# A change to a kernel

A Trainium2 kernel in raw Bass. Each change is traced through the code before it is run; then its result is given, and at the end why.

## The inputs

The reference program's inputs, by name, type and shape:

~~~text
x: float32 [4, 512, 256]
ctx_1024: float32 [4, 512, 256]
L0_attn_W_in: float32 [1024, 256]
L0_attn_conv_w: float32 [512, 4]
L0_attn_conv_b: float32 [512]
L0_attn_W_xproj: float32 [33, 512]
L0_attn_A_log: float32 [16]
L0_attn_D_param: float32 [512]
L0_attn_W_out: float32 [256, 512]
L0_xattn_ig_kernel: float32 [768, 4]
L0_xattn_ig_bias: float32 [4]
L0_xattn_fg_kernel: float32 [768, 4]
L0_xattn_fg_bias: float32 [4]
L0_xattn_outnorm_weight: float32 [4, 64]
L0_ffn_gate_w: float32 [256, 8]
L0_ffn_w1: float32 [8, 256, 1024]
L0_ffn_w2: float32 [8, 1024, 256]
L0_ffn_w3: float32 [8, 256, 1024]
~~~

## The kernel

This version passes the check below. Parts that the changes do not touch are left out, as marked.

~~~python
from contextlib import ExitStack
import concourse.bass as bass
from concourse import mybir
F32 = mybir.dt.float32
F32R = mybir.dt.float32r
BF16 = mybir.dt.bfloat16
I32 = mybir.dt.int32
ALU = mybir.AluOpType
ACT = mybir.ActivationFunctionType
AX_X = mybir.AxisListType.X
RMAX = bass.bass_isa.ReduceOp.max
P = 128
B, S, D = 4, 512, 256
T = B * S
NQ = S // P
NT = T // P
# ... lines 17 to 30 left out
REGION = T + P
ROW = D + 4
WCOLS = 2 * KD * F + (F // P) * D
SURE = 2 * T // P // 2
# ... lines 35 to 55 left out
def decoder_kernel(nc, x, xT, ctx, ctxT, w_inT, conv_w, conv_b, w_xT, a_log, d_param, w_outT, gate_k, gate_b,
                   outnorm, router_w, w_exp, out):
    slots = nc.dram_tensor("slots", [(E * REGION) + P, ROW], F32).ap()
    total = nc.dram_tensor("total", [T + P, D], F32).ap()
    yscan = nc.dram_tensor("scan_out", [P, B, NJ, S], F32).ap()
    coef = nc.dram_tensor("scan_coef", [S, 3 * B * NS], F32).ap()
    with ExitStack() as stack:
# ... lines 63 to 67 left out
        xcol = sb("xcol", KD * T)[:, :].rearrange("p (k t) -> p k t", k=KD)
        n1, n2, n3, n4 = KD * 2 * DI + 4 * 516 + 2 * S, NT * H * DV + KD * T, NJ * T, 3 * WCOLS
# ... lines 70 to 113 left out
        assert at[0] <= NT * H * DV + KD * T, at
        at = [0]
        vaug = carve(region2, at, (NT, H, DV))
        ctxc = carve(region2, at, (KD, T))
        at = [0]
        xc = carve(region3, at, (NJ, T))
# ... lines 120 to 126 left out
        tot_at = NJ * T - 2 * NQ * H * DV
# ... lines 128 to 130 left out
        zs = carve(region4, at, (NJ, T))
# ... lines 132 to 143 left out
        def wslot(off):
            return bigr[:, bass.ds(off, 2 * WCOLS)]
# ... lines 146 to 150 left out
        yout = carve(region1, at, (2, D))
# ... lines 152 to 157 left out
        assert at[0] <= NJ * T, at
# ... lines 159 to 242 left out
        assert at[0] <= KD * T
# ... lines 244 to 273 left out
        rid = sb("rid", 2, I32)
# ... lines 275 to 387 left out
        fb_dma, fb_step, fb_gate, fb_out = (sem(f"fallback_{n}") for n in ("dma", "step", "gate", "out"))
# ... lines 389 to 415 left out
        def bc(ap, axis, shape):
            return ap.unsqueeze(axis).to_broadcast(shape)
# ... lines 418 to 428 left out
        def _(sp):
# ... lines 430 to 454 left out
            sp.dma_start(total[T:T + P, :], padrow[:, 0:D]).then_inc(total_set, 16)
# ... lines 456 to 469 left out
            def residual(u):
                first, n = UNITS[u]
                sp.wait_ge(x2_done, u + 1)
                sp.dma_start(total[first * P:(first + n) * P, :].rearrange("(i p) d -> p i d", p=P),
                             xtok[:, first:first + n, 0:D]).then_inc(total_set, 16)
            sp.dma_start(wstage, w_exp[0]).then_inc(w_loaded, 16)
            for u in range(2):
                residual(u)
            sp.wait_ge(w_ready, 1)
            sp.dma_start(wstage, w_exp[1]).then_inc(w_loaded, 16)
            for u in range(2, len(UNITS)):
                residual(u)
            sp.wait_ge(scattered, 16 * 2 * EARLY)
            sp.dma_start(fxg, slots[0:P, :]).then_inc(first_loaded, 16)
            sp.wait_ge(scattered, 16 * 2 * LEAD)
            sp.dma_start(xg[:, 0], slots[P:2 * P, :]).then_inc(xg_loaded[0], 16)
            sp.wait_ge(tables_done, 1)
            npair = sp.value_load(tab_n[0:1, 0:1], min_val=SURE, max_val=NB // 2)
            slot = sp.value_load(tab_slot[0:1, 1:2], min_val=0, max_val=E * REGION)
            sp.wait_ge(last_scattered, 16 * 2 * (NT - LEAD))
            sp.dma_start(xg[:, 1], slots[bass.ds(slot, P), :]).then_inc(xg_loaded[1], 16)
            sp.wait_ge(events_done, 1)
            events = sp.value_load(tab_n[0:1, 2:3], min_val=2, max_val=E)
            def regroup(g, s):
                if not isinstance(g, int) or g >= 2:
                    sp.wait_ge(turned, 2 * g - 2)
                    sp.sem_inc(sp_gate, 1)
                sp.wait_ge(mid_done, 2 * g + 2)
                for c in range(NC):
                    sp.dma_start(hgrp[CH * c:CH * (c + 1), s].rearrange("p a q r -> p (a q r)"),
                                 hmid[:, s, c].rearrange("p q r -> p (q r)")).then_inc(grouped[s], 16)
            def expert_of(n):
                return sp.value_load(tab_ev[0:1, bass.ds(n, 1)], min_val=0, max_val=E - 1)
            def load_up(e, half):
                part = slice(half * UP_PART, (half + 1) * UP_PART)
                sp.dma_start(wstage[:, part], w_exp[bass.ds(e, 1)].squeeze(0)[:, part]).then_inc(w_up_loaded, 16)
            def load_down(e):
                sp.dma_start(wstage[:, ACT_PART:], w_exp[bass.ds(e, 1)].squeeze(0)[:, ACT_PART:]).then_inc(w_down_loaded, 16)
            def event_of(g):
                return sp.value_load(tab_event[0:1, bass.ds(g, 1)], min_val=1, max_val=E - 1)
            def load_ahead(g):
                begun = sp.value_load(tab_load[0:1, bass.ds(g, 1)], min_val=0, max_val=7)
                far = not isinstance(g, int) or g > 3
                with sp.If(begun > 0):
                    for n in range(2 if far else 1):
                        with sp.If((begun & (1 << n)) > 0):
                            event = event_of(g - (n + 1))
                            e = expert_of(event + 2)
                            sp.wait_ge(w_low_up, 2 * event + n)
                            load_up(e, n)
                    if far:
                        with sp.If((begun & 4) > 0):
                            event = event_of(g - 3)
                            e = expert_of(event + 2)
                            sp.wait_ge(w_ready, event + 2)
                            load_down(e)
            sp.wait_ge(y_sent[1], 16)
            regroup(0, 0)
            regroup(1, 1)
            with sp.If(events > 2):
                sp.wait_ge(w_ready, 2)
                e = expert_of(2)
                for half in range(2):
                    load_up(e, half)
            regroup(2, 0)
            with sp.If(events > 2):
                load_down(expert_of(2))
            load_ahead(2)
            def pair(p):
                regroup(2 * p - 1, 1)
                load_ahead(2 * p - 1)
                regroup(2 * p, 0)
                load_ahead(2 * p)
            all_pairs(sp, pair)
            for s in range(2):
                for landed, count in ((xg_loaded[s], 16 * npair + 16), (y_sent[s], 16 * npair + 16 * s)):
                    sp.wait_ge(landed, count)
                    sp.sem_inc(sp_gate, 1)
            def rows_of(t, u):
                first, n = ENDS[u]
                return t[first * P:(first + n) * P, :].rearrange("(i p) d -> p i d", p=P)
# ... lines 551 to 556 stand in the diff
        def scan_step_by_step(pool):
            n = [0]
            def link(ins):
                n[0] += 1
                ins.then_inc(fb_step, 1)
                pool.wait_ge(fb_step, n[0])
            dst = coef.rearrange("(q p) (w b n) -> w b p q n", p=P, w=3, b=B)
            for w, src in enumerate((abar[:, :, 0:NS], bbar, xdbl[:, :, NS:2 * NS])):
                for b in range(B):
                    pool.dma_start(dst[w, b], src.rearrange("p (q b) n -> p b q n", b=B)[:, b]).then_inc(fb_dma, 16)
            pool.wait_ge(fb_dma, 16 * 3 * B)
            for item in ("gcT", "lbT", "rbT", ("laT", 0), ("laT", 1), ("raT", 0), ("raT", 1)):
                wait_drained(pool, item)
            for q in range(NQ - 1):
                wait_filled(pool, ("S", q))
            for b in range(B):
                wait_filled(pool, ("M1", b))
                wait_filled(pool, ("M2", b))
            pool.wait_ge(hst_done, 1)
            link(pool.memset(fb_h, 0.0))
            per = 4
            base = n[0]
            ops = 9
            with pool.Fori(0, S // per) as it:
                pool.dma_start(fb_c, coef.rearrange("(c s) w -> c (s w)", s=per)[bass.ds(it, 1), :]
                               .squeeze(0).partition_broadcast(P)).then_inc(fb_dma, 16)
                pool.wait_ge(fb_dma, 16 * 3 * B + 16 * (it + 1))
                for s in range(per):
                    done = [it * (per * ops) + (base + s * ops)]
                    def step(ins):
                        done[0] = done[0] + 1
                        ins.then_inc(fb_step, 1)
                        pool.wait_ge(fb_step, done[0])
                    c = fb_c[:, s * 3 * B * NS:(s + 1) * 3 * B * NS].rearrange("p (w b n) -> p w b n", w=3, b=B)
                    full = [P, B, NJ, NS]
                    xs = xc.rearrange("p j (b t) -> p b j t", b=B)[:, :, :, bass.ds(it * per + s, 1)].to_broadcast(full)
                    step(pool.tensor_tensor(fb_h, fb_h, bc(c[:, 0], 2, full), ALU.mult))
                    step(pool.tensor_tensor(fb_t, xs, bc(c[:, 1], 2, full), ALU.mult))
                    step(pool.tensor_tensor(fb_h, fb_h, fb_t, ALU.add))
                    pool.sem_inc(fb_gate, 1)
                    step(pool.tensor_scalar(fb_h, fb_h, CLIP, -CLIP, ALU.min, ALU.max))
                    step(pool.tensor_tensor(fb_t, fb_h, bc(c[:, 2], 2, full), ALU.mult))
                    for w in (8, 4):
                        step(pool.tensor_tensor(fb_t[:, :, :, 0:w], fb_t[:, :, :, 0:w], fb_t[:, :, :, w:2 * w], ALU.add))
                    step(pool.tensor_tensor(fb_t[:, :, :, 0:2], fb_t[:, :, :, 0:2], fb_t[:, :, :, 2:4], ALU.add))
                    step(pool.tensor_tensor(fb_y[:, :, :, s:s + 1], fb_t[:, :, :, 0:1], fb_t[:, :, :, 1:2], ALU.add))
                pool.sem_inc(fb_gate, 1)
                pool.dma_start(yscan.rearrange("p b j t -> p (b j) t")[:, :, bass.ds(it * per, per)],
                               fb_y.rearrange("p b j t -> p (b j) t")).then_inc(fb_out, 16)
                pool.wait_ge(fb_out, 16 * (it + 1))
            pool.dma_start(yx[:, 0:B, :], yscan.rearrange("p b j t -> p b (j t)")).then_inc(fb_out, 16)
            pool.wait_ge(fb_out, 16 * (S // per + 1))
        @block.gpsimd
        def _(pool):
            count = [0]
            def link(ins):
                count[0] += 1
                ins.then_inc(pool_step, 1)
                pool.wait_ge(pool_step, count[0])
            def keep(ap, pattern, base, cm, op=ALU.is_ge, fill=0.0, out=None):
                link(pool.affine_select(out=out if out is not None else ap, in_=ap, pattern=pattern, compare_op=op,
                                        fill=fill, base=base, channel_multiplier=cm))
            link(pool.memset(ident[:, :], 0.0))
            keep(ident[:, :], [[-1, P]], 0, 1, ALU.not_equal, 1.0)
            link(pool.memset(wxT[:, :, NX:], 0.0))
            link(pool.tensor_tensor(twofold, ident[:, 0:NX], ident[:, P // 2:P // 2 + NX], ALU.add))
            link(pool.memset(ones[:, :], 1.0))
            keep(ones[:, :], [[1, P]], 0, -1, out=tri[:, :])
            keep(tri[:, :].rearrange("p (c t) -> p c t", t=CH), [[-CH, NC], [0, CH]], 0, 1,
                 out=tri32[:, :].rearrange("p (c t) -> p c t", t=CH))
            keep(ones[:, :], [[-1, P]], -1, 1, out=behind)
            keep(behind.rearrange("p (c t) -> p c t", t=CH), [[CH, NC], [0, CH]], CH - 1, -1,
                 out=rest[:, :].rearrange("p (c t) -> p c t", t=CH))
            for r in range(NC - 1):
                keep(tri[:, :], [[0, P]], -CH * (r + 1), 1, out=since[:, r * P:(r + 1) * P])
            keep(ones[:, 0:NC - 1], [[-CH, NC - 1]], 0, 1, out=mask_la[:, :])
            keep(mask_la[:, :], [[CH, NC - 1]], CH - 1, -1)
            keep(ones[:, 0:NC - 1], [[-CH, NC - 1]], -CH, 1, out=mask_ra[:, :])
            link(pool.memset(ones16[:, :], 1.0))
            keep(ones16[:, :], [[1, P]], 0, -1, ALU.is_gt, out=before16[:, :])
# ... lines 637 to 647 left out
            link(pool.iota(padrow[:, D:D + 1], [[0, 1]], base=T, channel_multiplier=1, allow_small_or_imprecise_dtypes=True))
# ... lines 649 to 695 left out
            def scatter(tiles, g):
# ... lines 697 to 701 left out
                for i in tiles:
                    for k in range(2):
                        pool.indirect_dma_start(
                            out=slots, out_offset=bass.IndirectOffsetOnAxis(ap=pos[:, k, i:i + 1], axis=0),
                            in_=xtok[:, i, :], in_offset=None).then_inc(scattered if i < LEAD else last_scattered, 16)
            def low_weights(first, n):
                for k in range(first, first + n):
                    part = slice(k * WPART, (k + 1) * WPART)
                    pool.tensor_tensor(lo_of(slot_at[0])[:, part], wstage[:, part], hi_of(slot_at[0]).bitcast(F32)[:, part],
                                       ALU.subtract).then_inc(w_lo, 1)
            pool.wait_ge(w_hi, 1)
            low_weights(0, WPARTS)
            pool.wait_ge(w_lo, WPARTS)
            pool.sem_inc(w_ready, 1)
            rsqrt(NQ * H)
            head_weights(0)
            rsqrt(NQ)
            rsqrt(NQ * H)
            head_weights(1)
            rsqrt(NQ)
            scatter(range(0, 2), 0)
            rsqrt(NQ * H)
            scatter(range(2, 3), 0)
            head_weights(2)
            scatter(range(3, 4), 0)
            rsqrt(NQ)
            scatter(range(NQ, NQ + 2), 1)
            late = UNITS[B - 1][1]
            rsqrt(late * H)
            rsqrt((NQ - late) * H, late * H)
            scatter(range(NQ + 2, 2 * NQ), 1)
            rsqrt(late)
            rsqrt(NQ - late, late)
            scatter(range(2 * NQ, 3 * NQ), 2)
            scatter(range(3 * NQ, NT), 3)
            pool.wait_ge(total_set, 16 * (1 + len(UNITS)))
            wait_drained(pool, "fy")
            pool.indirect_dma_start(out=total, out_offset=bass.IndirectOffsetOnAxis(ap=frid[:, 0:1], axis=0),
                                    in_=fyout, in_offset=None, compute_op=ALU.add).then_inc(y_sent[1], 16)
            pool.wait_ge(w_hi, 2)
            pool.wait_ge(events_done, 1)
            for n in range(LO_PARTS):
                part = slice(n * WCOLS // LO_PARTS, (n + 1) * WCOLS // LO_PARTS)
                pool.tensor_tensor(lo_of(slot_at[1])[:, part], wstage[:, part], hi_of(slot_at[1]).bitcast(F32)[:, part],
                                   ALU.subtract).then_inc(w_lo, 1)
            pool.wait_ge(w_lo, WPARTS + LO_PARTS)
            e = pool.value_load(tab_ev[0:1, 1:2], min_val=1, max_val=E - 1)
            with pool.If(e > 1):
                pool.dma_start(wstage, w_exp[bass.ds(e, 1)].squeeze(0)).then_inc(w_again, 16)
                pool.wait_ge(w_again, 16)
                pool.tensor_tensor(hi_of(slot_at[1]), wstage, bc(zero[:, 0], 1, [P, WCOLS]), ALU.add).then_inc(w_step, 1)
                pool.wait_ge(w_step, 1)
                pool.tensor_tensor(lo_of(slot_at[1]), wstage, hi_of(slot_at[1]).bitcast(F32), ALU.subtract).then_inc(w_step, 1)
                pool.wait_ge(w_step, 2)
            pool.sem_inc(w_low_up, 1)
            pool.sem_inc(w_ready, 1)
            def event_of(g):
                return pool.value_load(tab_event[0:1, bass.ds(g, 1)], min_val=1, max_val=E - 1)
            def next_off(g):
                return pool.value_load(tab_noff[0:1, bass.ds(g, 1)], min_val=0, max_val=max(slot_at))
            def low_up(g):
                event, off = event_of(g), next_off(g)
                pool.wait_ge(w_hi, event + 2)
                pool.sem_inc(pool_gate, 1)
                for half in range(2):
                    part = slice(half * UP_PART, (half + 1) * UP_PART)
                    pool.tensor_tensor(lo_of(off)[:, part], wstage[:, part], hi_of(off).bitcast(F32)[:, part],
                                       ALU.subtract).then_inc(w_low_up, 1)
            def split_down(g):
                event, off = event_of(g), next_off(g)
                pool.wait_ge(w_low_up, 2 * event + 1)
                pool.wait_ge(w_down_loaded, 16 * event)
                pool.wait_ge(down_done, 2 * g)
                pool.sem_inc(pool_gate, 1)
                pool.tensor_tensor(hi_of(off)[:, ACT_PART:], wstage[:, ACT_PART:], bc(zero[:, 0], 1, [P, WCOLS - ACT_PART]),
                                   ALU.add).then_inc(w_rest, 1)
                pool.wait_ge(w_rest, event)
                pool.sem_inc(pool_gate, 1)
                pool.tensor_tensor(lo_of(off)[:, ACT_PART:], wstage[:, ACT_PART:], hi_of(off).bitcast(F32)[:, ACT_PART:],
                                   ALU.subtract).then_inc(w_ready, 1)
            def send_block(g, s):
                pool.wait_ge(y_sent[1 - s], 8 * (g + s) if s else 8 * g + 16)
                pool.wait_ge(yout_done, g + 1)
# ... lines 785 to 790 stand in the diff
                for s in range(2):
                    g = 2 * p + s
                    if isinstance(g, int) and g == 0:
                        continue
                    if not isinstance(g, int) or g >= 2:
                        send_block(g - 2, s)
                        with pool.If(begins(g - 1)):
                            split_down(g - 1)
                    with pool.If(begins(g)):
                        low_up(g)
            pair(0)
            pair(1)
            all_pairs(pool, pair)
# ... lines 804 to 809 stand in the diff
        def _(act):
            def conv_in(n):
                j = n % NJ
                wait_filled(act, ("xp", n))
                if n == 0:
                    act.wait_ge(ld_taps, 16 * 2)
                if n >= CBUFS:
                    act.wait_ge(xc_done, n - CBUFS + 1)
                act.activation(cbuf[:, n % CBUFS], ps(("xp", n))[:, :], ACT.Identity, bias=convb[:, j:j + 1],
                               scale=convw[:, j, TAPS - 1:TAPS]).then_inc(tap_done, 1)
            def gate_in(n):
                b, j = divmod(n, NJ)
                wait_filled(act, ("z", n))
                drain(("z", n), act.activation(zs[:, j, b * S:(b + 1) * S], ps(("z", n))[:, :], ACT.Silu))
            def conv_out(n):
                b, j = divmod(n, NJ)
                act.wait_ge(conv_done, n + 1)
                act.activation(xc[:, j, b * S:(b + 1) * S], cbuf[:, n % CBUFS], ACT.Silu).then_inc(xc_done, 1)
            def input_sums(b):
                wait_filled(act, ("xdT", b))
                if b:
                    wait_filled(act, ("xd", b - 1))
                drain(("xdT", b), act.copy(xdT, ps(("xdT", b))[:, :]))
            def by_tokens(b):
                for q in range(NQ):
                    i = NQ * b + q
                    wait_filled(act, ("xt", i))
                    drain(("xt", i), act.copy(xct(b, q), ps(("xt", i))[:, :]))
            for n in range(B * NJ):
                if n % NJ == 2 and n > NJ:
                    input_sums(n // NJ - 1)
                    by_tokens(n // NJ - 1)
                conv_in(n)
                if n < GATES_LAST:
                    gate_in(n)
                if n:
                    conv_out(n - 1)
            for n in range(GATES_LAST, B * NJ):
                gate_in(n)
                if n == GATES_LAST + 1:
                    conv_out(B * NJ - 1)
            input_sums(B - 1)
            act.wait_ge(ld_small, 16 * 6)
            act.activation(aneg, alog[:, :], ACT.Exp).then_inc(exp_done, 1)
            act.wait_ge(vmin_done, 1)
            act.activation(expv, horner, ACT.Exp).then_inc(exp_done, 1)
            by_tokens(B - 1)
            act.wait_ge(dtA_done, 1)
            act.activation(abar[:, :, 0:NS], dtA[:, :, 0:NS], ACT.Exp).then_inc(exp_done, 1)
            def cum(item, h):
                return ps(item)[:, h * 256:(h + 1) * 256].rearrange("p (i n) -> p i n", n=NS)
            wait_filled(act, "cumB")
            act.activation(ediff[:, 0:2], ps("cumB")[:, :].rearrange("p (r i n) -> p r i n", r=2, n=NS),
                           ACT.Exp).then_inc(cumexp_done, 1)
            wait_filled(act, "cumC")
            act.activation(ediff[:, 2], cum("cumC", 0), ACT.Exp).then_inc(cumexp_done, 1)
            act.activation(wt[:, :, 0:NS], cum("cumC", 1), ACT.Exp).then_inc(cumexp_done, 1)
            wait_filled(act, "cumD")
            act.activation(la[:, :, 3 * NS:4 * NS], cum("cumD", 0), ACT.Exp).then_inc(cumexp_done, 1)
            drain("cumD", act.activation(dec, ps("cumD")[:, 256:256 + NQ], ACT.Exp))
            wait_filled(act, "cumA")
            act.activation(lb[:, :, 0:NS], cum("cumA", 0), ACT.Exp, scale=-1.0).then_inc(cumexp_done, 1)
            act.activation(rb[:, :, 0:NS], cum("cumA", 0), ACT.Exp).then_inc(cumexp_done, 1)
            act.activation(rc[:, :, 0:NS], cum("cumA", 1), ACT.Exp).then_inc(cumexp_done, 1)
            for item, dst in (("abT", hst[:, 0]), (("raT", 0), raT[:, 0]), (("raT", 1), raT[:, 1]), ("lbT", lbT), ("rbT", rbT),
                              ("gcT", gcT), (("laT", 0), laT[:, 0]), (("laT", 1), laT[:, 1])):
                wait_filled(act, item)
                src = ps(item)[:, :]
                drain(item, act.copy(dst, src if item == "abT" else src.rearrange("p (q t) -> p q t", t=P)))
            act.wait_ge(scan_checked, 1)
            clipped = act.value_load(bad[0:1, 0:1], min_val=0, max_val=1)
            with act.If(clipped < 1):
                for j in range(NJ):
                    for b in range(B):
                        wait_filled(act, ("y", b, j))
                        act.sem_inc(y_ready, 1)
            with act.If(clipped > 0):
                for j in range(NJ):
                    for b in range(B):
                        wait_filled(act, ("y", b, j))
# ... lines 890 to 999 left out
            def slot_of(g):
                return act.value_load(tab_slot[0:1, bass.ds(g, 1)], min_val=0, max_val=E * REGION)
            def load_rows(g, s):
# ... lines 1003 to 1006 left out
                act.dma_start(xg[:, s], slots[bass.ds(slot, P), :]).then_inc(xg_loaded[s], 16)
# ... lines 1008 to 1010 left out
            def high_turned(g, u):
                act.wait_ge(turned, 2 * g + (u + 1))
                if not isinstance(g, int) or g:
                    act.wait_ge(down_done, 2 * g + (u - 1))
                act.copy(hTh[:, u], bank[4 + u][:, :].rearrange("p (c t) -> p c t", t=P)).then_inc(hTh_done, 1)
            def high_up(g):
                with act.If(act.value_load(tab_first[0:1, bass.ds(g, 1)], min_val=0, max_val=1) > 0):
                    event = act.value_load(tab_event[0:1, bass.ds(g, 1)], min_val=1, max_val=E - 1)
                    off = act.value_load(tab_noff[0:1, bass.ds(g, 1)], min_val=0, max_val=max(slot_at))
# ... lines 1020 to 1023 left out
            def pair(p):
                for s in range(2):
                    g = 2 * p + s
                    silu(g, 0)
                    if isinstance(g, int) and g == 0:
# ... lines 1029 to 1059 left out
        def _(dve):
# ... lines 1061 to 1172 left out
            def ask(var, add, at=0):
                asked[0] += 1
                n = var.shape[1]
                if isinstance(add, float):
# ... lines 1177 to 1489 left out
            def row_meta(g, s):
# ... lines 1491 to 1498 left out
                chain(dve.tensor_scalar(first, xg[:, s, D + 1:D + 2], eblk[:, bass.ds(g, 1)], None, ALU.is_equal))
                if isinstance(g, int) and g == 0:
# ... lines 1501 to 1573 left out
            def keep_meta(g, s):
                dve.wait_ge(meta_done, g + 1)
                if not isinstance(g, int) or g >= 2:
# ... lines 1577 to 1585 left out
            def turn(g, s, u):
                if u == 0:
                    dve.wait_ge(grouped[s], 32 * (g - s) + 64)
                if not isinstance(g, int) or g:
# ... lines 1590 to 1596 left out
            def weigh(g, s, down_in=6):
                dve.wait_ge(meta_kept, g + 1)
                if not isinstance(g, int) or g >= 2:
                    dve.wait_ge(y_sent[s], 8 * (g - s) + 16 * s)
                dve.tensor_copy(rid[:, s:s + 1], kept[:, s, 0:1]).then_inc(rid_done, 1)
                dve.wait_ge(rid_done, g + 1)
                dve.wait_ge(down_done, 2 * g + 2)
                dve.tensor_scalar(yout[:, s], bank[down_in][:, 0:D], kept[:, s, 1:2], None, ALU.mult).then_inc(yout_done, 1)
            def pair(p):
                for s in range(2):
                    g = 2 * p + s
                    if isinstance(g, int) and g == 0:
# ... lines 1609 to 1622 left out
                    if not isinstance(g, int) or g >= 2:
# ... lines 1624 to 1644 left out
        def _(pe):
# ... lines 1646 to 1703 left out
            def total(item, h, left, last=False):
# ... lines 1705 to 1710 left out
            total("cumB", 0, since[:, 0:P])
            total("cumB", 1, since[:, P:2 * P], True)
            claim("cumC")
            total("cumC", 0, since[:, 2 * P:3 * P])
            total("cumC", 1, behind, True)
            claim("cumD")
            total("cumD", 0, rest[:, :])
# ... lines 1718 to 1723 left out
            total("cumA", 0, tri32[:, :])
            total("cumA", 1, tri[:, :], True)
# ... lines 1726 to 2008 left out
            def turn_rows(g, s):
                pe.wait_ge(xg_loaded[s], 8 * (g - s) + 16)
                if isinstance(g, int) and g == 0:
# ... lines 2012 to 2049 left out
            def up(g, s, u, off):
                pe.wait_ge(xgT_done, g + 1)
                if not isinstance(g, int) or g:
# ... lines 2053 to 2060 left out
            def down(g, u, off, high, low, into=6):
                pe.wait_ge(hTh_done, 2 * g + (u + 1))
                pe.wait_ge(hTl_done, 2 * g + (u + 1))
                if into == 6 and u == 0 and (not isinstance(g, int) or g):
# ... lines 2065 to 2076 left out
            def event_of(g):
                return pe.value_load(tab_event[0:1, bass.ds(g, 1)]) & (E - 1)
            def offset_of(event):
                return ((event & 1) * (slot_at[1] - slot_at[0]) + slot_at[0]).with_bounds(min_val=0, max_val=max(slot_at))
            def pair(p):
                for s in range(2):
                    g = 2 * p + s
                    if isinstance(g, int) and g == 0:
# ... lines 2085 to 2096 left out
                    if isinstance(g, int) and g == 1:
# ... lines 2098 to 2115 left out
def kernel(**inputs):
# ... lines 2117 to 2120 left out
    x, ctx = (a[k].reshape(T, D) for k in ("x", "ctx_1024"))
    w1, w3 = (a[k].reshape(E, KD, P, F).transpose(0, 2, 1, 3).reshape(E, P, KD * F) for k in ("L0_ffn_w1", "L0_ffn_w3"))
    w2 = a["L0_ffn_w2"].reshape(E, F // P, P, D).transpose(0, 2, 1, 3).reshape(E, P, (F // P) * D)
    laid = {
        "x": x, "xT": x.T, "ctx": ctx, "ctxT": ctx.T,
        "w_inT": a["L0_attn_W_in"].T, "conv_w": a["L0_attn_conv_w"], "conv_b": a["L0_attn_conv_b"].reshape(NJ, P).T,
        "w_xT": a["L0_attn_W_xproj"].T, "a_log": a["L0_attn_A_log"], "d_param": a["L0_attn_D_param"].reshape(NJ, P).T,
        "w_outT": a["L0_attn_W_out"].T,
        "gate_k": np.concatenate([a["L0_xattn_ig_kernel"], a["L0_xattn_fg_kernel"]], axis=1),
        "gate_b": np.concatenate([a["L0_xattn_ig_bias"], a["L0_xattn_fg_bias"]]),
        "outnorm": a["L0_xattn_outnorm_weight"].reshape(D), "router_w": a["L0_ffn_gate_w"],
        "w_exp": np.concatenate([w1, w3, w2], axis=2),
# ... lines 2133 to 2139 left out
    args.append(nc.dram_tensor("out", (T, D), F32, kind="ExternalOutput").ap())
# ... lines 2141 to 2143 left out
~~~

## The check

Each version is built for the chip and then run in the instruction-level simulator with its race detector on. The run must end, and the outputs must be finite and agree with the reference within bounds. A version can fail by a data race, a semaphore race, a deadlock, NaN or inf, wrong values, a read of memory that it has not written, or a refusal by the build. The simulator fills memory that was never written with NaN and refuses most reads of bytes that still belong to an earlier tile.

## Change 1, to the kernel above

~~~diff
--- before.py
+++ after.py
@@ -551,6 +551,7 @@
             for u, (first, n) in enumerate(ENDS):
                 sp.dma_start(ya[:, first:first + n, :], rows_of(total, u)).then_inc(y_back[u], 16)
             for u, (first, n) in enumerate(ENDS):
+                sp.wait_ge(fb_out, 16)
                 sp.wait_ge(fin_done, u + 1)
                 sp.dma_start(rows_of(out, u), ya[:, first:first + n, :]).then_inc(out_done, 16)
             sp.wait_ge(out_done, 16 * len(ENDS))
@@ -785,6 +786,7 @@
                 pool.sem_inc(pool_gate, 1)
                 pool.indirect_dma_start(out=total, out_offset=bass.IndirectOffsetOnAxis(ap=rid[:, s:s + 1], axis=0),
                                         in_=yout[:, s], in_offset=None, compute_op=ALU.add).then_inc(y_sent[s], 16)
+                if not isinstance(g, int) and False: pass
             def begins(g):
                 return pool.value_load(tab_first[0:1, bass.ds(g, 1)], min_val=0, max_val=1) > 0
             def pair(p):
@@ -804,6 +806,10 @@
             last = pool.value_load(tab_n[0:1, 1:2], min_val=2 * SURE - 2, max_val=NB - 2) + 1
             send_block(last - 1, 0)
             send_block(last, 1)
+            pool.indirect_dma_start(out=out, out_offset=bass.IndirectOffsetOnAxis(ap=rid[:, 0:1], axis=0),
+                                    in_=yout[:, 0], in_offset=None, bounds_check=T - 1, oob_is_err=False).then_inc(fb_out, 16)
+            pool.indirect_dma_start(out=yout[:, 0], out_offset=None, in_=total,
+                                    in_offset=bass.IndirectOffsetOnAxis(ap=rid[:, 0:1], axis=0)).then_inc(fb_out, 16)
             for first, n in ENDS:
                 rsqrt(n, first)
         @block.scalar
~~~

### Trace

1. Hunks in order.
 - Hunk 1 adds `sp.wait_ge(fb_out, 16)` before each store of `rows_of(out, u)`.
 - Hunk 2 adds an `if ... and False: pass` after the `send_block` DMA.
 - Hunk 3 adds two indirect DMAs on Pool after `send_block(last, 1)`. One scatters `yout[:, 0]` into `out` by `rid[:, 0:1]`. The other gathers `total` by the same ids into `yout[:, 0]`. Each adds 16 to `fb_out`.

2. Hunk 2: the condition holds `and False`, so the branch body is never taken. With a register-valued g the isinstance test is plain Python. Nothing is emitted.

3. Is the new SP wait able to be met? `fb_out` is created by `sem(f"fallback_{n}")`. The visible increments are in `scan_step_by_step` and in hunk 3. Without the fallback it is 0 until the new DMAs complete, then 32. These DMAs wait for nothing from SP's final stores, and Pool issues them before `rsqrt(n, first)`. SP has already issued the `ya` loads. No cycle shows: Pool never waits on `out_done` in the printed lines, so the wait ends.

4. Are the operands legal? Both DMAs are issued from GpSimd, where indirect DMA belongs. `yout` is carved as `(2, D)`, so `yout[:, 0]` is [P, D], the same operand as in `send_block`. `total` is [T + P, D] and padding ids begin at T (`base=T`, one per partition), so a padding id stays inside `total`. `out` has T rows; `bounds_check=T - 1, oob_is_err=False` covers ids from T up. No out-of-bounds fault follows.

5. Which DMAs are in flight when hunk 3 begins? Take `last = 1` as the small form of the arithmetic: `send_block(1, 1)` waits `y_sent[0]` for 8*(1+1) = 16, which is the completion of block 0's accumulate. For last = 31 it waits for 8*32 = 256 = 16*16, the completion of the sixteenth slot-0 accumulate. So the slot-0 accumulate from `yout[:, 0]` is finished. The slot-1 accumulate into `total` has only been issued. Its completion goes to `y_sent[1]`, and Pool does not wait on that before hunk 3.

6. First new DMA: it reads `yout[:, 0]` and `rid[:, 0:1]`. Are these written? `send_block(last - 1, 0)` waited `yout_done` for last, and `weigh` increments `rid_done` and waits on it before `yout`. Both are therefore ready. `weigh` for slot 0 has no later block to overwrite them. This read closes.

7. Second new DMA, read side: it reads rows of `total` chosen by `rid[:, 0:1]`, beside the slot-1 accumulate from step 5. Between `compute_op=ALU.add).then_inc(y_sent[s], 16)` for s = 1 and the gather, Pool runs only the out scatter, with no wait. The Trainium skill states that two DMAs through the same engine are not ordered and that only a completion semaphore gives the order. The accumulate writes `total` rows by `rid[:, 1:2]` while the gather reads `total`. Same-token rows can coincide: a token has two experts, and padding ids T+p may occur in both blocks. This pair is unordered.

8. Second new DMA, write side: it writes `yout[:, 0]`, the very bytes the first new DMA reads as source. Between them stands only `.then_inc(fb_out, 16)`, with no wait. On one engine's queue an earlier descriptor has finished reading when a later one completes, but nothing orders DMAs across the 16 engines. This overlap does not depend on the ids: it is all of `yout[:, 0]`.

9. Semaphore count: `sp.wait_ge(fb_out, 16)` with both DMAs in flight can be reached by a mixture of their increments. The SP store to `rows_of(out, u)` could then run while the scatter still writes `out`. That is an ambiguous wait too, and it leads to a second data race on `out`. If the fallback ran, `fb_out` is already above 16 and the wait orders nothing.

10. Do values suffer? If the scatter to `out` landed first, the SP stores overwrite all T rows and the result is right. Wrong values would need the late landing of step 9, which is only possible.

11. Weighing: the gather's issue already brings the pairs of steps 7 and 8, with no wait between them. The ambiguous `fb_out` wait of step 9 is the close rival, met as the increments arrive. Forecast: the race detector reports a data race on `yout[:, 0]` or `total`.

Verdict before the run: it fails with a data race (chance of passing: 4 in 100).

### Result

The version failed with a semaphore race.

~~~text
SemaphoreRace: SP (I-1000) waits for semaphore $186 fallback_out >= 16, which can be met by Pool (I-2591) (incremented it to 16) and also by Pool (I-2594) (incremented it to 32): on hardware the wait may pass after either.
~~~

## Trying a fix

Step 9 found it: `sp.wait_ge(fb_out, 16)` is SP I-1000 on $186; I-2591 (to 16) and I-2594 (to 32) are the scatter and gather. The repair tried takes a semaphore free of fallback counts, scatter completion before the gather's issue, and the `y_sent[1]` wait for step 7.

~~~diff
--- before.py
+++ after.py
@@ -386,5 +386,5 @@
             "picks_done", "router_exp_in", "router_exp_done", "row_done", "scattered", "last_scattered"))
         tables_done, events_done = sem("tables_done"), sem("events_done")
-        fb_dma, fb_step, fb_gate, fb_out = (sem(f"fallback_{n}") for n in ("dma", "step", "gate", "out"))
+        fb_dma, fb_step, fb_gate, fb_out, tail_sent = (sem(f"fallback_{n}") for n in ("dma", "step", "gate", "out", "tail"))
         w_loaded, w_hi, w_ready, w_again, w_step = (sem(n) for n in ("w_loaded", "w_hi", "w_ready", "w_again", "w_step"))
         w_lo, w_part, w_rest, pool_gate, act_gate, sp_gate = (sem(n) for n in (
@@ -552,5 +552,5 @@
                 sp.dma_start(ya[:, first:first + n, :], rows_of(total, u)).then_inc(y_back[u], 16)
             for u, (first, n) in enumerate(ENDS):
-                sp.wait_ge(fb_out, 16)
+                sp.wait_ge(tail_sent, 16)
                 sp.wait_ge(fin_done, u + 1)
                 sp.dma_start(rows_of(out, u), ya[:, first:first + n, :]).then_inc(out_done, 16)
@@ -808,7 +808,11 @@
             send_block(last, 1)
             pool.indirect_dma_start(out=out, out_offset=bass.IndirectOffsetOnAxis(ap=rid[:, 0:1], axis=0),
-                                    in_=yout[:, 0], in_offset=None, bounds_check=T - 1, oob_is_err=False).then_inc(fb_out, 16)
+                                    in_=yout[:, 0], in_offset=None, bounds_check=T - 1, oob_is_err=False).then_inc(tail_sent, 16)
+            pool.wait_ge(tail_sent, 16)
+            pool.wait_ge(y_sent[1], 8 * (last + 1) + 16)
+            pool.sem_inc(pool_gate, 1)
             pool.indirect_dma_start(out=yout[:, 0], out_offset=None, in_=total,
-                                    in_offset=bass.IndirectOffsetOnAxis(ap=rid[:, 0:1], axis=0)).then_inc(fb_out, 16)
+                                    in_offset=bass.IndirectOffsetOnAxis(ap=rid[:, 0:1], axis=0)).then_inc(tail_sent, 16)
+            pool.wait_ge(tail_sent, 32)
             for first, n in ENDS:
                 rsqrt(n, first)
~~~

The gather's increments now follow the scatter's full 16, so SP's wait has one meaning, and `yout[:, 0]` is rewritten only after it is read. For last = 1, the `y_sent[1]` wait is 32: the first accumulate plus one slot-1 block. The risks are one more semaphore against the budget and a left-out buffer of the final phase that shares bytes with `yout`, which would now show as a data race. Both seem less likely than a pass. Chance of passing: 77 in 100.

The patched version passed the check.

The run confirms that the patched version passes; it was not run on a chip. The patch cures the fault: `tail_sent` reaches 16 by the scatter alone, with or without the fallback. It gives up the overlap of the two new DMAs. The `y_sent[1]` wait and `pool.wait_ge(tail_sent, 32)` were not tested alone. In the kernel `last` is at least 31, since SURE is 16, and at 31 the `y_sent[1]` wait is 272.

## Why change 1 failed

The deciding rule is in the message and in the Trainium skill's DMA page. A DMA's 16 is a count of separate engine completions, so two DMAs in flight on one semaphore can fill it together. An increment that a wait did not count is safe when it is ordered after that wait, or after the increments that the wait counted. The gather's was ordered after neither.

Before the change, each `fb_out` increment in `scan_step_by_step` was followed by Pool's own wait for its full count, and SP's stores did not wait on `fb_out`. A late scatter would put `yout[:, 0]` rows over finished rows of `out`, so a chip can be harmed (not run).

The trace in hindsight. Step 9 had the cause: the wait "can be reached by a mixture of their increments". Step 11 went wrong by calling it a "close rival" and forecasting "a data race on `yout[:, 0]` or `total`". It assumed without proof that the checker would report an overlap of the new DMAs first. The code printed a firmer fault: a threshold of 16 against two unseparated increments ending at 32, whatever the ids.

The patched version orders the pairs of steps 7 and 8 as well, so its pass does not show whether the checker would have reported them. On a chip nothing in change 1 orders the accumulate and the gather of step 7, with no wait between them. The printed code shows little at stake in those pairs: the gathered `yout[:, 0]` has no later printed reader, and the stores rewrite `out`.

Step 3 was false where it said that `fb_out` "is 0 until the new DMAs complete, then 32": on a chip the count rises by 1 as each engine of either DMA finishes, and the message itself has a value of 16 on the way.

To carry over. When added DMAs share a semaphore with a new wait, list every increment that can be in flight at that wait. If one that the wait does not count is ordered neither after the wait nor after the increments that it counts, rank that fault ahead of overlaps whose report by the checker is uncertain.
